# A change to a kernel

A Trainium2 kernel in raw Bass. Each change is traced through the code before it is run; then its result is given, and at the end why.

## The inputs

From the reference program:

~~~python
kernel_name = 'mk_sandwich_d1_jaxref_r4_6f48b5'
~~~

The reference program's inputs, by name, type and shape:

~~~text
L0_attn_x: float32 [4, 1024, 256]
L0_attn_w1: float32 [256, 256]
L0_attn_w2: float32 [256, 256]
L0_attn_w3: float32 [256, 256]
L0_attn_conv_w: float32 [256, 1, 3]
L0_attn_conv_b: float32 [256]
L0_attn_A_w: float32 [512, 256]
L0_attn_A_b: float32 [512]
L0_attn_B_w: float32 [512, 256]
L0_attn_B_b: float32 [512]
L0_attn_C_w: float32 [256, 512]
L0_attn_C_b: float32 [256]
L0_attn_D_w: float32 [256, 256]
L0_attn_D_b: float32 [256]
L0_attn_dl_w: float32 [512, 256]
L0_attn_dl_b: float32 [512]
L0_ffn_ln_gamma: float32 [256]
L0_ffn_ln_beta: float32 [256]
L0_ffn_router_w: float32 [256, 8]
L0_ffn_gate_up_w: float32 [8, 256, 2048]
L0_ffn_down_w: float32 [8, 1024, 256]
L0_ffn_shared_gate_up_w: float32 [256, 512]
L0_ffn_shared_down_w: float32 [256, 256]
~~~

## The kernel

This version passes the check below. Parts that the changes do not touch are left out, as marked.

~~~python
import concourse.bass as bass
from concourse import mybir
from contextlib import ExitStack
F32 = mybir.dt.float32
F32R = mybir.dt.float32r
I32 = mybir.dt.int32
ALU = mybir.AluOpType
ACT = mybir.ActivationFunctionType
AX = mybir.AxisListType
P = 128
B, L, D, H = 4, 1024, 256, 512
E, F, FS, K = 8, 1024, 256, 2
T = B * L
DC, HC, FC, SC = D // P, H // P, F // P, FS // P
HALF = 512
HT = HALF // P
LT = L // P
TT = T // P
# ... lines 19 to 23 left out
DD_AT = C_AT + HC * D
W_COLS = DD_AT + DC * D
W1_AT, W2_AT, W3_AT = 0, DC * D, 2 * DC * D
RT_AT = 3 * DC * D
F_COLS = RT_AT + DC * E
SGU_AT, SDN_AT = 0, DC * 2 * FS
S_COLS = SDN_AT + SC * D
V_CW, V_CB = 0, 3 * DC
V_AB = V_CB + DC
V_BB, V_DLB = V_AB + HC, V_AB + 2 * HC
V_CDB = V_DLB + HC
V_G, V_BE = V_CDB + 2 * DC, V_CDB + 3 * DC
V_COLS = V_BE + DC
G = 256
GT = G // P
NG = (T * K + E * (G - 1)) // G
CW = 4 * P + D
# ... lines 41 to 46 stand in the diff
        loaded = [ctx.enter_context(nc.semaphore(f"prep_loaded{i}")) for i in range(len(weights))]
        vec_loaded = ctx.enter_context(nc.semaphore("vec_loaded"))
        full_loaded = ctx.enter_context(nc.semaphore("full_loaded"))
# ... lines 50 to 70 left out
        def _(act):
            for n, (r, hi, lo, at, src, chunks) in enumerate(parts):
                cols = chunks * src.shape[1]
                act.wait_ge(loaded[n], 16)
                nc.scalar.activation(hi[:, at:at + cols], r[:, at:at + cols], ACT.Copy).then_inc(hi_ready, 1)
# ... lines 76 to 89 left out
        def _(pool):
            nc.gpsimd.memset(ident[:, :], 0.0).then_inc(made, 1)
            pool.wait_ge(made, 1)
            nc.gpsimd.affine_select(out=ident[:, :], in_=ident[:, :], compare_op=ALU.not_equal, fill=1.0,
# ... lines 94 to 102 left out
def mixer(nc, x, w_e, w_s, xs_dram, x1_dram, n_dram, pick, val, slot_f, fill, w_hi, w_lo, w_full, vec, ident, zeros, ones, neg_half, neg_one, eps):
    with ExitStack() as ctx:
        def sb(name, shape, dt=F32):
            return ctx.enter_context(nc.sbuf_tensor(name, shape, dt))
        def sem(name):
            return ctx.enter_context(nc.semaphore(name))
        x_in = sb("x_in", [P, LT, D])
# ... lines 110 to 120 left out
        h_hi = [sb(f"h_hi{i}", [P, HC, HALF], F32R) for i in range(2)]
        h_lo = [sb(f"h_lo{i}", [P, HC, HALF], F32R) for i in range(2)]
        s = sb("s", [P, DC, HALF])
# ... lines 124 to 130 stand in the diff
        ve = sb("ve", [P, LT])
        rs = sb("rs", [P, LT])
        nm = sb("nm", [P, LT])
# ... lines 134 to 142 left out
        nm4 = sb("nm4", [P, HT])
# ... lines 144 to 150 left out
        run_sum = sb("run_sum", [P, E, HT])
        count = sb("count", [P, E])
# ... lines 153 to 165 stand in the diff
        mv_ready, rs_ready, xn_ready = sem("mv_ready"), sem("rs_ready"), sem("xn_ready")
        t1_done, xt_ready = sem("t1_done"), sem("xt_ready")
# ... lines 168 to 177 left out
        mv2_ready, rs2_ready, yn_ready = sem("mv2_ready"), sem("rs2_ready"), sem("yn_ready")
        x1_ready, mv3_ready, rs4_ready, n2_ready = sem("x1_ready"), sem("mv3_ready"), sem("rs4_ready"), sem("n2_ready")
# ... lines 180 to 187 stand in the diff
        y_n = g[:, :, :].rearrange("p c l -> p (c l)").rearrange("p (t d) -> p t d", d=D)
        LINKS = 20 + 2 * K
# ... lines 190 to 192 left out
        counts = banks[5][:, HT * E:(HT + 2) * E]
        ORDER = {
            "tensor":
                "a2 d0.4' d1.11'' d1.0' d1.1' d1.2' d0.7' a3 d0.8' d0.9' d1.4' dl0 dl1 d0.11' dl2 dl3 "
                "b0 b1 dl4 b2 dl5 d1.7' b3 dl6 b4 d1.8' d0.0 b5 d0.1 dl7 b6 d0.2 b7 d1.9'",
            "scalar":
                "a1 abar7' w13' hi6' w14' hi7' d1.10'' w15' a2 d0.6' w0 d1.1' d0.16' w1 a3 d1.2' d0.7' w2 a4 d0.8' w3 "
                "a5 w4 d0.10' w5 exp0 ln0 exp1 ln1 d1.6' w6 exp2 exp3 w7 abar0 ln2 abar1 w8 d1.16' hi0 ln3 exp4 abar2 w9 "
                "hi1 abar3 ln4 exp5 hi2 w10 d1.7' exp6 hi3 ln5 ln6 w11 abar4 abar5 d1.8' w12 d0.1 exp7 hi4 abar6 hi5 "
                "ln7 d0.2",
            "vector":
                "a0 w12' cap7' scan6' da7' w13' d0.3' scan7' w14' d1.10'' d1.11'' w15' d0.5' d1.12'' d0.6' w0 w1 d1.3' "
# ... lines 205 to 212 stand in the diff
            for word in ORDER[name].split():
                stage = word.rstrip("'")
# ... lines 215 to 232 left out
            with eng.Fori(lags, B) as b:
                turn(b, 0, lags)
            for b in range(B, B + lags):
                turn(b, b - B + 1, lags)
# ... lines 237 to 239 left out
        def _(sp):
            def load_x(b):
                sp.dma_start(x_in[:, :, :], x[b, :, :].rearrange("(t p) d -> p t d", p=P)).then_inc(x_loaded, 16)
            def passed(semaphore, value):
                sp.wait_ge(semaphore, value)
                sp.sem_inc(sp_seen, 1)
            def rows_of(half):
                return slice(half * HALF, (half + 1) * HALF)
            def load_xr(b, half):
                k = b * 2 + half
                passed(x1_stored, k * 16 + 16)
                passed(n2_ready, k + 1)
                sp.dma_start(xr[:, :, :], x[b, rows_of(half), :].rearrange("(t p) d -> p t d", p=P)).then_inc(xr_loaded, 16)
            def store_x1(b, half):
                passed(x1_ready, b * 2 + half + 1)
# ... lines 255 to 275 stand in the diff
            load_x(1)
            for n in range(6, 12):
                next_chunk(0, n)
# ... lines 279 to 297 left out
            with sp.Fori(1, B - 1) as b:
                batch_dmas(b, False)
            batch_dmas(B - 1, True)
            load_xr(B - 1, 0)
            for n in range(12, 16):
                next_chunk(B - 1, n)
            store_x1(B - 1, 0)
            store_n(B - 1, 0)
            load_xr(B - 1, 1)
# ... lines 307 to 315 stand in the diff
                nc.tensor.matmul(out, hi, x_hi, start=first, stop=False)
                nc.tensor.matmul(out, hi, x_lo, start=False, stop=False)
                return nc.tensor.matmul(out, lo, x_hi, start=False, stop=last)
            def full(out, w, x, first, last):
                return nc.tensor.matmul(out, w, x, start=first, stop=last)
            def a_stage(b, a):
                if a == 2:
                    pe.wait_ge(xn_ready, b + 1)
                    pe.wait_ge(bx_ready, b * NU + 2)
                    for n in range(4):
                        half, c = n // 2, n % 2
                        for t in range(HT):
                            i = nc.tensor.transpose(banks[n][:, t * P:(t + 1) * P],
                                                    x_in[:, half * HT + t, c * P:(c + 1) * P], ident[:, :])
                        i.then_inc(t1_done, 1)
                if a == 3:
                    for n in range(4):
# ... lines 333 to 335 left out
                        for c in range(DC):
                            i = full(banks[n][:, :], W(w_full, W1_AT, c, D, o * P), xt[:, c, cols], c == 0, c == DC - 1)
                        i.then_inc(u_done, 1)
            def dl_a(b, n):
# ... lines 340 to 344 left out
                for at, bank, done, free in ((DL_AT, n % 2, dl_done, delta_ready), (A_AT, 2 + n % 2, a_done, da_ready)):
                    pe.wait_ge(free, b * NU + n + 1)
                    for c in range(DC):
                        i = product(banks[bank][:, :], W(w_hi, at, c, H, j * P), W(w_lo, at, c, H, j * P),
                                    xs_hi[:, c, cols], xs_lo[:, c, cols], c == 0, c == DC - 1)
                    i.then_inc(done, 1)
            def b_unit(b, n):
# ... lines 352 to 354 left out
                for c in range(DC):
                    i = product(banks[4][:, :], W(w_hi, B_AT, c, H, j * P), W(w_lo, B_AT, c, H, j * P),
# ... lines 357 to 363 left out
            def d_stage(k, half, d):
                if d in (0, 1):
# ... lines 366 to 369 left out
                    out = banks[6 + o][:, :]
                    for c in range(DC):
                        product(out, W(w_hi, DD_AT, c, D, o * P), W(w_lo, DD_AT, c, D, o * P),
# ... lines 373 to 375 left out
                    for c in range(HC):
                        i = product(out, W(w_hi, C_AT, c, D, o * P), W(w_lo, C_AT, c, D, o * P),
                                    h_hi[half][:, c, :], h_lo[half][:, c, :], False, c == HC - 1)
                    i.then_inc(s_done, 1)
                if d == 2:
                    pe.wait_ge(s_ready, 2 * k + 2)
                    for o in range(DC):
                        for c in range(DC):
                            i = full(banks[6 + o][:, :], W(w_full, W2_AT, c, D, o * P), s[:, c, :], c == 0, c == DC - 1)
                        i.then_inc(g_done, 1)
                if d == 4:
                    pe.wait_ge(z_ready, k + 1)
                    for t in range(HT):
                        at = (t % 2) * D
                        out = banks[6 + t // 2][:, at:at + D]
                        toks = slice(t * P, (t + 1) * P)
                        for c in range(DC):
                            full(out, g[:, c, toks], W(w_full, W3_AT, c, D, 0, D), c == 0, False)
                        for c in range(DC):
                            part = banks[6 + t // 2][:, at + c * P:at + (c + 1) * P]
                            i = full(part, s[:, c, toks], ident[:, :], False, c == DC - 1)
                        i.then_inc(w3_done, 1)
                if d in (7, 8):
                    c = d - 7
                    if c == 0:
                        pe.wait_ge(n2_ready, k + 2)
                        pe.wait_ge(slots_ready, k + 1)
# ... lines 403 to 409 stand in the diff
                    for t in range(HT):
                        toks = slice(t * P, (t + 1) * P)
                        for c in range(DC):
                            i = full(banks[5][:, t * E:(t + 1) * E], xnt[:, c, toks], W(w_full, RT_AT, c, E, 0, E),
                                     c == 0, c == DC - 1)
                    i.then_inc(logits_done, 1)
                if d == 11:
                    pe.wait_ge(counted, k + 1)
                    if isinstance(k, int) and k == 0:
# ... lines 419 to 423 left out
        def _(act):
# ... lines 425 to 429 left out
            def a_stage(b, a):
                if a == 1:
                    act.wait_ge(rs_ready, b + 1)
                    for t in range(LT):
                        i = nc.scalar.activation(x_in[:, t, :], x_in[:, t, :], ACT.Identity, bias=nm[:, t:t + 1],
                                                 scale=rs[:, t:t + 1])
                    i.then_inc(xn_ready, 1)
                if a == 2:
                    if not (isinstance(b, int) and b == 0):
                        act.wait_ge(xs_lo_ready, b)
                    for n in range(4):
                        half, c = n // 2, n % 2
                        act.wait_ge(t1_done, b * 4 + n + 1)
                        nc.scalar.activation(xt[:, c, half * HALF:(half + 1) * HALF], banks[n][:, :],
                                             ACT.Copy).then_inc(xt_ready, 1)
                if a == 3:
                    act.wait_ge(cv_ready, b * 2 + 2)
                    for n in range(4):
                        half, o = n // 2, n % 2
                        act.wait_ge(u_done, b * 4 + n + 1)
                        nc.scalar.activation(u[:, o, 1 + half * HALF:1 + (half + 1) * HALF],
                                             banks[n][:, :], ACT.Copy).then_inc(u_copied, 1)
                if a == 4:
                    for o in range(DC):
                        act.wait_ge(u_copied, b * 4 + 3 + o)
                        nc.scalar.activation(cv[:, o, :], u[:, o, 1:L + 1], ACT.Identity,
                                             bias=vec[:, V_CB + o:V_CB + o + 1],
                                             scale=vec[:, V_CW + 3 * o + 1:V_CW + 3 * o + 2]).then_inc(cv0_ready, 1)
                if a == 5:
# ... lines 459 to 462 left out
                    for o in range(DC):
                        act.wait_ge(silu_ready, b * 2 + o + 1)
                        nc.scalar.activation(xs_hi[:, o, :], cv[:, o, :], ACT.Copy).then_inc(xs_hi_ready, 1)
            def c_stage(b, kind, n):
                if kind != "hi":
                    take_table("exp_ln")
                if kind == "exp":
# ... lines 470 to 472 left out
                    nc.scalar.activation(delta[:, n % 2, :], banks[n % 2][:, :], ACT.Exp,
                                         bias=vec[:, V_DLB + j:V_DLB + j + 1]).then_inc(exp_ready, 1)
                if kind == "ln":
                    act.wait_ge(capped, b * NU + n + 1)
                    nc.scalar.activation(delta[:, n % 2, :], delta[:, n % 2, :], ACT.Ln, bias=1.0).then_inc(ln_ready, 1)
# ... lines 478 to 481 left out
                if kind == "hi":
                    half, j = UNITS[n]
                    act.wait_ge(h_ready, b * NU + n + 1)
                    nc.scalar.activation(h_hi[half][:, j, :], h[:, n % 2, :], ACT.Copy).then_inc(h_hi_ready, 1)
            def d_stage(k, half, d):
                if d == 1:
                    act.wait_ge(w3_done, k * 4 + 4)
                    for o in range(DC):
                        act.wait_ge(s_done, 2 * k + o + 3)
                        bank = banks[6 + o]
                        nc.scalar.activation(s[:, o, :], bank[:, :], ACT.Identity, bias=cdb[:, o:o + 1]).then_inc(s_ready, 1)
                if d == 2:
                    take_table("silu")
                    if not (isinstance(k, int) and k == 0):
                        act.wait_ge(x1_ready, k)
                    for o in range(DC):
                        act.wait_ge(g_done, 2 * k + o + 1)
                        nc.scalar.activation(g[:, o, :], banks[6 + o][:, :], ACT.Silu).then_inc(g_ready, 1)
                if d == 6:
                    act.wait_ge(rs2_ready, k + 1)
                    for t in range(HT):
                        i = nc.scalar.activation(y_n[:, t, :], banks[6 + t // 2][:, (t % 2) * D:(t % 2 + 1) * D],
                                                 ACT.Identity, bias=nm2[:, t:t + 1], scale=rs2[:, t:t + 1])
# ... lines 505 to 515 stand in the diff
                    c = d - 7
                    act.wait_ge(t2_done, 2 * k + c + 1)
                    nc.scalar.activation(xnt[:, c, :], banks[5][:, :], ACT.Identity,
                                         bias=vec[:, V_BE + c:V_BE + c + 1],
                                         scale=vec[:, V_G + c:V_G + c + 1]).then_inc(xnt_ready, 1)
                if d == 10:
                    take_table("exp_ln")
# ... lines 523 to 530 stand in the diff
            def moments(source, stats, out, n, order, count, ready):
                for t in range(n):
                    i = nc.vector.bn_stats(stats[:, t, :], source(t))
                i.then_inc(order, 1)
                dve.wait_ge(order, count)
                dve.sem_inc(stats_seen, 1)
# ... lines 537 to 556 left out
            def c_stage(b, kind, n):
# ... lines 558 to 561 left out
                if kind == "da":
                    dve.wait_ge(ln_ready, b * NU + n + 1)
                    nc.vector.scalar_tensor_tensor(out=delta[:, n % 2, :], in0=banks[n % 2][:, :],
# ... lines 565 to 568 left out
                    nc.vector.scalar_tensor_tensor(out=decay[:, n % 2, :], in0=banks[2 + n % 2][:, :],
                                                   scalar=vec[:, V_AB + j:V_AB + j + 1], in1=delta[:, n % 2, :],
                                                   op0=ALU.add, op1=ALU.mult).then_inc(da_ready, 1)
                if kind == "scan":
# ... lines 573 to 582 left out
                    nc.vector.scalar_tensor_tensor(out=bx[:, :], in0=banks[4][:, :],
# ... lines 584 to 589 left out
            def d_stage(k, half, d):
# ... lines 591 to 593 left out
                out = lambda t: banks[6 + t // 2][:, (t % 2) * D:(t % 2 + 1) * D]
# ... lines 595 to 597 left out
                if d == 6:
                    dve.wait_ge(yn_ready, k + 2)
                    dve.wait_ge(xr_loaded, k * 16 + 16)
                    nc.vector.tensor_tensor(xr[:, :, :], xr[:, :, :], y_n[:, :, :], ALU.add).then_inc(x1_ready, 1)
                    dve.wait_ge(x1_ready, k + 1)
                    moments(lambda t: xr[:, t, :], st2[:, HT:, :], mv2[:, HT:, :], HT, d_order, k * 2 + 2, mv3_ready)
                tiles = bass.ds(k * HT, HT)
# ... lines 605 to 609 left out
                if d == 10:
                    l = banks[5][:, 0:HT * E].rearrange("p (t e) -> p t e", e=E)
# ... lines 612 to 614 left out
                if d == 11:
# ... lines 616 to 619 left out
                    for m in range(K):
# ... lines 621 to 635 left out
                if d == 12:
# ... lines 637 to 641 left out
                    link(nc.vector.tensor_tensor(run_sum[:, :, :], run_sum[:, :, :],
                                                 offset[:, :].unsqueeze(2).to_broadcast([P, E, HT]), ALU.add), 19)
                    for m in range(K):
# ... lines 645 to 651 stand in the diff
            nc.vector.tensor_tensor(cdb[:, :], vec[:, V_CDB:V_CDB + DC], vec[:, V_CDB + DC:V_CDB + 2 * DC],
                                    ALU.add).then_inc(start_made, 1)
# ... lines 654 to 658 left out
            dve.sem_inc(slots_ready, 1)
            dve.sem_inc(yn_ready, 1)
            dve.sem_inc(route_steps, 1)
            dve.sem_inc(delta_ready, 2)
            dve.sem_inc(da_ready, 2)
            dve.sem_inc(bx_ready, 2)
            dve.sem_inc(cv_ready, 2)
# ... lines 666 to 672 stand in the diff
        def _(pool):
            def chain(order, first, steps):
# ... lines 675 to 700 left out
            def d_stage(k, half, d):
# ... lines 702 to 707 left out
                if d == 6:
                    var = mv2[:, HT:2 * HT, 1]
                    pool.wait_ge(mv3_ready, k + 1)
                    chain(pool_d, k * 11 + 3, [(ve3[:, :], var, eps[:, 0:HT], ALU.add),
# ... lines 712 to 717 left out
                                              (nm4[:, :], mv2[:, HT:2 * HT, 0], rs4[:, :], ALU.mult),
                                              (nm4[:, :], nm4[:, :], neg_one[:, 0:HT], ALU.mult)]).then_inc(rs4_ready, 1)
                if d >= 12:
                    t = d - 12
                    if t == 0:
                        pool.wait_ge(slots_ready, k + 2)
# ... lines 724 to 731 stand in the diff
                                    base=0, pattern=[[1, P]], channel_multiplier=-1).then_inc(before_made, 1)
            pool.sem_inc(h_lo_ready, 2)
# ... lines 734 to 742 stand in the diff
    return dram.rearrange("b l d -> (b l) d").rearrange("(c t p) d -> c p t d", t=TC, p=P)
def plan(nc, shared, s_hi, s_lo, xs_dram, pick, val, slot_f, fill, slot, weight, group_expert, group_change, group_row, zeros, tables):
    with ExitStack() as ctx:
        def sb(name, shape, dt=F32):
            return ctx.enter_context(nc.sbuf_tensor(name, shape, dt))
        def sem(name):
            return ctx.enter_context(nc.semaphore(name))
        raw_s = sb("raw_s", [P, S_COLS])
        start_row, limits, group_no, number = tables
        end_row = sb("end_row", [P, E], I32)
# ... lines 753 to 771 left out
        def _(sp):
# ... lines 773 to 776 left out
            for e in range(E):
                row = sp.value_load(end_row[0:1, e:e + 1], min_val=e * CAP, max_val=e * CAP + T)
                sp.dma_start(xs_dram[bass.ds(row, G), :].rearrange("(p m) d -> p (m d)", p=P),
                             zeros[:, 0:GT * D]).then_inc(ends_cleared, 16)
            sp.wait_ge(ends_cleared, 16 * E)
        @block.scalar
        def _(act):
            for n, (at, src, chunks) in enumerate(shared):
                cols = slice(at, at + chunks * src.shape[1])
                act.wait_ge(loaded[n], 16)
                nc.scalar.activation(s_hi[:, cols], raw_s[:, cols], ACT.Copy).then_inc(s_hi_ready, 1)
# ... lines 788 to 794 left out
        def _(dve):
# ... lines 796 to 826 left out
            for k in range(K):
# ... lines 828 to 831 left out
            nc.vector.tensor_copy(slot[:, :, :], slot_f[:, :, :])
            link(nc.vector.tensor_tensor(total[:, :], val[0][:, :], val[1][:, :], ALU.add))
            link(nc.vector.reciprocal(total[:, :], total[:, :]))
            for k in range(K):
                nc.vector.tensor_tensor(weight[:, :, k], val[k][:, :], total[:, :], ALU.mult)
def experts(nc, w_s, xs_dram, y_dram, group_expert, group_change, group_row, vec, ident):
    with ExitStack() as ctx:
        def sb(name, shape, dt=F32):
            return ctx.enter_context(nc.sbuf_tensor(name, shape, dt))
        def sem(name):
            return ctx.enter_context(nc.semaphore(name))
        LAG = 3
        w = sb("w_ring", [P, FC, 2 * CW], F32R)
        e_hi, e_lo = w[:, :, 0:CW], w[:, :, CW:2 * CW]
        rows = sb("x_rows", [P, 2, GT, D])
# ... lines 847 to 852 left out
        y = sb("y", [P, 2, GT, D])
# ... lines 854 to 857 left out
        loaded = [sem(f"chunk_loaded{f}") for f in range(FC)]
# ... lines 859 to 872 left out
        def _(sp):
            def load_rows(g, par):
                row = sp.value_load(group_row[0:1, bass.ds(g, 1)], min_val=0, max_val=E * CAP - G)
                sp.dma_start(rows[:, par, :, :], xs_dram[bass.ds(row, G), :].rearrange("(t p) d -> p t d", p=P)
                             ).then_inc(rows_loaded[par], 16)
            def load_chunk(g, f, e, new):
                sp.wait_ge(down_done, g * FC + f + 1)
# ... lines 880 to 884 left out
            def turn(g, par):
                e = sp.value_load(group_expert[0:1, bass.ds(g, 1)], min_val=0, max_val=E - 1)
                new = sp.value_load(group_change[0:1, bass.ds(g, 1)], min_val=0, max_val=1)
                for f in range(FC):
                    load_chunk(g, f, e, new)
                    if f == 1:
                        if not (isinstance(g, int) and g == 0):
                            sp.wait_ge(x_turned, g * DC + DC)
                        load_rows(g + 1, 1 - par)
                        if not (isinstance(g, int) and g < 2):
# ... lines 895 to 907 left out
        def _(pe):
            def turn_rows(g, par, c):
                if c == 0:
                    pe.wait_ge(rows_loaded[par], (g_half(g, par)) * 16 + 16)
                pe.wait_ge(x_f_ready, g * DC + c + 1)
                for t in range(GT):
                    i = nc.tensor.transpose(x_ps[:, t * P:(t + 1) * P], rows[:, par, t, c * P:(c + 1) * P], ident[:, :])
                i.then_inc(x_turned, 1)
            def gate_up(g, par, f):
# ... lines 917 to 919 left out
                pe.wait_ge(h_ready, g * FC + f + 1)
# ... lines 921 to 928 left out
            def down(g, par, f):
                pe.wait_ge(h_lo_ready, g * FC + f + 1)
                if f == 0:
                    pe.wait_ge(y_ready, g + 1)
                for t in range(GT):
                    toks = slice(t * P, (t + 1) * P)
                    out = down_ps[par][t][:, 0:D]
                    nc.tensor.matmul(out, hg_hi[:, f % 4, toks], e_hi[:, f, 4 * P:CW], start=f == 0, stop=False)
                    nc.tensor.matmul(out, hg_hi[:, f % 4, toks], e_lo[:, f, 4 * P:CW], start=False, stop=False)
                    i = nc.tensor.matmul(out, hg_lo[:, f % 4, toks], e_hi[:, f, 4 * P:CW], start=False, stop=f == FC - 1)
                i.then_inc(down_done, 1)
            def turn(g, par):
                for f in range(FC):
# ... lines 942 to 944 left out
                    elif not (isinstance(g, int) and g == 0):
                        down(g - 1, 1 - par, FC + f - LAG)
# ... lines 947 to 951 left out
            for f in range(FC - LAG, FC):
                down(NG - 1, (NG - 1) % 2, f)
        @block.scalar
        def _(act):
            def rows_hi(g, par, c):
                act.wait_ge(x_turned, g * DC + c + 1)
                nc.scalar.activation(xg_hi[:, par, c, :], x_ps[:, 0:G], ACT.Identity,
                                     bias=vec[:, V_BE + c:V_BE + c + 1],
                                     scale=vec[:, V_G + c:V_G + c + 1]).then_inc(x_hi_ready, 1)
                nc.scalar.activation(xg_f[:, c, :], x_ps[:, 0:G], ACT.Identity,
                                     bias=vec[:, V_BE + c:V_BE + c + 1],
                                     scale=vec[:, V_G + c:V_G + c + 1]).then_inc(x_f_ready, 1)
            def h_high(g, f):
                act.wait_ge(h_ready, g * FC + f + 1 + 2)
                nc.scalar.activation(hg_hi[:, f % 4, :], gate[:, f % 4, :], ACT.Copy).then_inc(h_hi_ready, 1)
            def turn(g, par):
                for f in range(FC):
                    if f >= 1:
                        h_high(g, f - 1)
                    elif not (isinstance(g, int) and g == 0):
                        h_high(g - 1, FC - 1)
                    act.wait_ge(clipped, g * FC + f + 1)
# ... lines 974 to 976 left out
            act.sem_inc(down_done, FC)
# ... lines 978 to 980 left out
            h_high(NG - 1, FC - 1)
        @block.vector
        def _(dve):
# ... lines 984 to 987 left out
            def copy_y(g, par):
                dve.wait_ge(down_done, (g + 1) * FC + FC)
                dve.wait_ge(y_stored[par], (g_half(g, par)) * 16 + 16)
                for t in range(GT):
                    i = nc.vector.tensor_copy(y[:, par, t, :], down_ps[par][t][:, 0:D])
                i.then_inc(y_ready, 1)
            def h_low(g, f):
                dve.wait_ge(h_hi_ready, g * FC + f + 1)
                nc.vector.tensor_tensor(hg_lo[:, f % 4, :], gate[:, f % 4, :], hg_hi[:, f % 4, :],
                                        ALU.subtract).then_inc(h_lo_ready, 1)
            def turn(g, par):
                for f in range(FC):
                    dve.wait_ge(gu_done, g * FC + f + 1)
# ... lines 1001 to 1004 left out
                    elif not (isinstance(g, int) and g == 0):
                        h_low(g - 1, FC - 1)
                    dve.wait_ge(silu_ready, g * FC + f + 1)
                    nc.vector.tensor_tensor(gate[:, f % 4, :], gu_ps[f % 2][:, G:2 * G], gate[:, f % 4, :],
                                            ALU.mult).then_inc(h_ready, 1)
                    if f == LAG and not (isinstance(g, int) and g == 0):
# ... lines 1011 to 1013 left out
            dve.sem_inc(x_f_ready, 1)
            dve.sem_inc(h_ready, 2)
            dve.sem_inc(y_ready, 2)
            for par in range(2):
                dve.sem_inc(y_stored[par], 16)
# ... lines 1019 to 1021 left out
            h_low(NG - 1, FC - 1)
            copy_y(NG - 1, 0)
def g_half(g, par):
    if isinstance(g, int):
        return g // 2
    return (g - par) // 2
def combine(nc, y_dram, n_dram, x1_dram, out, slot, weight, s_hi, s_lo, vec, ident, neg_half, eps):
    with ExitStack() as ctx:
        def sb(name, shape, dt=F32):
            return ctx.enter_context(nc.sbuf_tensor(name, shape, dt))
        def sem(name):
            return ctx.enter_context(nc.semaphore(name))
        x1 = sb("c_x1", [P, 2, TC, D])
        n_rows = sb("c_n", [P, 2, TC, D])
        ye = sb("c_ye", [P, 2, TC, K, D])
        acc = sb("c_acc", [P, 2, TC, D])
# ... lines 1038 to 1071 left out
        def _(sp):
            def load_n(c, par):
                sp.dma_start(n_rows[:, par, :, :], token_rows(n_dram)[c, :, :, :]).then_inc(n_loaded[par], 16)
# ... lines 1075 to 1085 left out
            def x1_next(c, par):
                sp.wait_ge(stored[par], g_half(c, par) * 16 + 16)
# ... lines 1088 to 1104 left out
        def _(pool):
# ... lines 1106 to 1112 left out
            for c in range(NC):
                if c >= 2:
                    pool.wait_ge(mixed, c - 1)
                for t in range(TC):
                    for k in range(K):
                        nc.gpsimd.indirect_dma_start(
                            out=ye[:, c % 2, t, k, :], out_offset=None, in_=y_dram,
                            in_offset=bass.IndirectOffsetOnAxis(ap=slot[:, c * TC + t, k:k + 1], axis=0)
# ... lines 1121 to 1125 left out
        def _(pe):
            def turned(c, par):
                pe.wait_ge(n_loaded[par], g_half(c, par) * 16 + 16)
                pe.wait_ge(nt_hi_ready, c * DC + DC)
                pe.wait_ge(nt_f_ready, c * DC + DC)
                for f in range(DC):
                    for t in range(TC):
                        i = nc.tensor.transpose(nt_ps[f][:, t * P:(t + 1) * P], n_rows[:, par, t, f * P:(f + 1) * P],
                                                ident[:, :])
# ... lines 1135 to 1146 left out
            def down(c):
                pe.wait_ge(mixed_one, c + 1)
                pe.wait_ge(hid_lo_ready, c + 1)
                for t in range(TC):
                    toks = slice(t * P, (t + 1) * P)
                    out_ps = down_ps[t // 2][:, (t % 2) * D:(t % 2 + 1) * D]
                    for f in range(SC):
                        cols = slice(SDN_AT + f * D, SDN_AT + (f + 1) * D)
# ... lines 1155 to 1170 left out
        def _(act):
            def turned(c):
                for f in range(DC):
# ... lines 1174 to 1177 left out
                    nc.scalar.activation(nt_hi[:, f, :], nt_ps[f][:, :], ACT.Identity, bias=b, scale=g).then_inc(nt_hi_ready, 1)
                    nc.scalar.activation(nt_f[:, f, :], nt_ps[f][:, :], ACT.Identity, bias=b, scale=g).then_inc(nt_f_ready, 1)
# ... lines 1180 to 1183 left out
            def hidden_high(c):
                act.wait_ge(down_done, c + 1)
                act.wait_ge(hid_ready, c * SC + SC + SC)
                nc.scalar.activation(hid_hi[:, :, :], gate[:, :, :], ACT.Copy).then_inc(hid_hi_ready, 1)
# ... lines 1188 to 1194 left out
            act.sem_inc(nt_hi_ready, DC)
            act.sem_inc(nt_f_ready, DC)
# ... lines 1197 to 1202 left out
        def _(dve):
# ... lines 1204 to 1206 left out
            def clip(c, f):
                dve.wait_ge(gate_done, c * SC + f + 1)
                if f == 0 and not (isinstance(c, int) and c == 0):
# ... lines 1210 to 1218 left out
            def mix(c, par, m):
                if m == 0:
                    dve.wait_ge(out_ready, c + 1)
                    dve.wait_ge(down_done, c + 2)
                    dve.wait_ge(gathered[par], g_half(c, par) * 16 * TC * K + 16 * TC * K)
                for t in range(TC):
                    before = down_ps[t // 2][:, (t % 2) * D:(t % 2 + 1) * D] if m == 0 else acc[:, par, t, :]
                    j = nc.vector.scalar_tensor_tensor(out=acc[:, par, t, :], in0=ye[:, par, t, m, :],
                                                       scalar=weight[:, bass.ds(c * TC + t, 1), m:m + 1].rearrange("p t k -> p (t k)"),
                                                       in1=before, op0=ALU.mult, op1=ALU.add)
                j.then_inc(mixed_one if m == 0 else mixed, 1)
            def stats(c, par):
# ... lines 1231 to 1235 left out
                dve.sem_inc(seen, 1)
# ... lines 1237 to 1245 left out
            def finish(c, par):
                dve.wait_ge(normed, c + 1)
                dve.wait_ge(x1_loaded[par], g_half(c, par) * 16 + 16)
# ... lines 1249 to 1268 left out
            dve.sem_inc(mixed_one, 1)
            dve.sem_inc(out_ready, 2)
            dve.sem_inc(hid_ready, SC)
            dve.sem_inc(up_done, SC)
            dve.sem_inc(down_done, 1)
# ... lines 1274 to 1283 left out
def program(nc, d, out):
    scratch = lambda name, shape: nc.dram_tensor(name, shape, F32, kind="Internal").ap()
    x1_dram = scratch("x1_scratch", (B, L, D))
    n_dram = scratch("n_scratch", (B, L, D))
    xs_dram = scratch("xs_scratch", (E * CAP, D))
    y_dram = scratch("y_scratch", (NG * G, D))
    w_s = scratch("w_split", (E, FC, P, 2 * CW))
    with ExitStack() as ctx:
        def sb(name, shape, dt=F32):
            return ctx.enter_context(nc.sbuf_tensor(name, shape, dt))
        vec = sb("vec", [P, V_COLS])
        slot = sb("slot", [P, TT, K], I32)
# ... lines 1296 to 1304 left out
        ident = sb("ident", [P, P])
# ... lines 1306 to 1345 left out
~~~

## The check

Each version is built for the chip and then run in the instruction-level simulator with its race detector on. The run must end, and the outputs must be finite and agree with the reference within bounds. A version can fail by a data race, a semaphore race, a deadlock, NaN or inf, wrong values, a read of memory that it has not written, or a refusal by the build. The simulator fills memory that was never written with NaN and refuses most reads of bytes that still belong to an earlier tile.

## Change 1, to the kernel above

~~~diff
--- before.py
+++ after.py
@@ -41,6 +41,7 @@
 MAXG = T // G + 1
 CAP = T + G
 WB = E * FC // B
+WS = 4
 def split_weights(nc, weights, full, consts, w_hi, w_lo, w_full, vec, ident, zeros, ones, neg_half, neg_one, eps, tables):
     with ExitStack() as ctx:
         raw = ctx.enter_context(nc.sbuf_tensor("raw_w", [P, W_COLS], F32))
@@ -124,7 +125,7 @@
         g = sb("g", [P, DC, HALF])
         xr = sb("xr", [P, HT, D])
         xnt = sb("xnt", [P, DC, HALF])
-        n2 = sb("n2", [P, HT, D])
+        n2 = sb("n2", [P, 2, HT, D])
         cdb = sb("cdb", [P, DC])
         st = sb("st", [P, LT, 6])
         mv = sb("mv", [P, LT, 2])
@@ -153,13 +154,14 @@
         offset = sb("offset", [P, E])
         before = sb("before", [P, P])
         slot_half = sb("slot_half", [P, HT, K])
-        slot_now = sb("slot_now", [P, HT, K], I32)
-        e_raw = sb("e_raw", [P, 2, CW])
-        e_high = sb("e_high", [P, 2, CW])
+        slot_now = sb("slot_now", [P, 2, HT, K], I32)
+        e_raw = sb("e_raw", [P, WS, CW])
+        e_high = sb("e_high", [P, WS, CW])
         banks = [ctx.enter_context(nc.psum_tensor(f"bank{i}", [P, HALF], F32)) for i in range(8)]
         x_loaded = sem("x_loaded")
         xr_loaded = sem("xr_loaded")
-        x1_stored, n_stored, scattered = sem("x1_stored"), sem("n_stored"), sem("scattered")
+        x1_stored = sem("x1_stored")
+        n_stored, scattered = [sem(f"n_stored{i}") for i in range(2)], [sem(f"scattered{i}") for i in range(2)]
         stats_seen, sp_seen = sem("stats_seen"), sem("sp_seen")
         a_order, d_order, start_made = sem("a_order"), sem("d_order"), sem("start_made")
         pool_a, pool_d = sem("pool_a"), sem("pool_d")
@@ -180,8 +182,8 @@
         t2_done, xnt_ready, logits_done = sem("t2_done"), sem("xnt_ready"), sem("logits_done")
         shifted, probs_exp, counted = sem("shifted"), sem("probs_exp"), sem("counted")
         counts_done, route_steps, slots_ready = sem("counts_done"), sem("route_steps"), sem("slots_ready")
-        e_raw_loaded = [sem(f"e_raw_loaded{i}") for i in range(2)]
-        e_stored = [sem(f"e_split_stored{i}") for i in range(2)]
+        e_raw_loaded = [sem(f"e_raw_loaded{i}") for i in range(WS)]
+        e_stored = [sem(f"e_split_stored{i}") for i in range(WS)]
         e_hi_made, e_lo_made = sem("e_hi_made"), sem("e_lo_made")
         pool_seen, before_set, before_made = sem("pool_seen"), sem("before_set"), sem("before_made")
         block = ctx.enter_context(nc.Block())
@@ -205,8 +207,8 @@
                 "w2 a4 w3 d0.10' w4 a6 d0.11' w5 cap0 d1.5' da0 cap1 w6 d0.12' da1 cap2 w7 d1.6' cap3 scan0 w8 da2 scan1 "
                 "cap4 da3 w9 scan2 da4 w10 scan3 cap5 cap6 w11 da5 scan4 da6 scan5",
             "gpsimd":
-                "a0 lo5' lo6' lo7' d0.5' d1.12'' d1.13'' d1.14'' d1.15'' d0.6' d1.5' d0.12' d0.13' d0.14' "
-                "d0.15' d1.6' lo0 lo1 lo2 lo3 lo4",
+                "a0 lo5' lo6' lo7' d0.5' d0.6' d1.12'' d1.13'' d1.14'' d1.15'' d1.5' d1.6' d0.12' lo0 d0.13' lo1 "
+                "d0.14' lo2 d0.15' lo3 lo4",
         }
         def run(eng, name, a_stage, c_stage, d_stage, w_stage=None):
             order = []
@@ -255,21 +257,23 @@
                 sp.dma_start(x1_dram[b, rows_of(half), :].rearrange("(t p) d -> p t d", p=P), xr[:, :, :]).then_inc(x1_stored, 16)
             def store_n(b, half):
                 passed(n2_ready, b * 2 + half + 2)
-                sp.dma_start(n_dram[b, rows_of(half), :].rearrange("(t p) d -> p t d", p=P), n2[:, :, :]).then_inc(n_stored, 16)
+                sp.dma_start(n_dram[b, rows_of(half), :].rearrange("(t p) d -> p t d", p=P), n2[:, half, :, :]).then_inc(n_stored[half], 16)
             def load_raw(b, n):
-                sp.dma_start(e_raw[:, n % 2, :], w_e[b * 2 + n // FC, n % FC, :, :]).then_inc(e_raw_loaded[n % 2], 16)
+                b, n = b + n // WB, n % WB
+                sp.dma_start(e_raw[:, n % WS, :], w_e[b * 2 + n // FC, n % FC, :, :]).then_inc(e_raw_loaded[n % WS], 16)
             def next_chunk(b, n):
+                if not (isinstance(b, int) and b * WB + n + WS - 1 >= B * WB):
+                    if not (isinstance(b, int) and b * WB + n == 0):
+                        slot = (n + WS - 1) % WS
+                        sp.wait_ge(e_stored[slot], b * (WB // WS * 32) + (n + WS - 1) // WS * 32)
+                    load_raw(b, n + WS - 1)
                 sp.wait_ge(e_lo_made, b * WB + n + 1)
                 to = w_s[b * 2 + n // FC, n % FC, :, :]
-                sp.dma_start(to[:, 0:CW], e_high[:, n % 2, :]).then_inc(e_stored[n % 2], 16)
-                sp.dma_start(to[:, CW:2 * CW], e_raw[:, n % 2, :]).then_inc(e_stored[n % 2], 16)
-                if isinstance(b, int) and b * WB + n == B * WB - 1:
-                    return
-                if not (isinstance(b, int) and b * WB + n == 0):
-                    sp.wait_ge(e_stored[(n + 1) % 2], b * (WB // 2 * 32) + (n + 1) // 2 * 32)
-                load_raw(b + (n + 1) // WB, (n + 1) % WB)
+                sp.dma_start(to[:, 0:CW], e_high[:, n % WS, :]).then_inc(e_stored[n % WS], 16)
+                sp.dma_start(to[:, CW:2 * CW], e_raw[:, n % WS, :]).then_inc(e_stored[n % WS], 16)
             load_x(0)
-            load_raw(0, 0)
+            for n in range(WS - 1):
+                load_raw(0, n)
             for n in range(6):
                 next_chunk(0, n)
             passed(t1_done, 4)
@@ -307,9 +311,10 @@
             store_x1(B - 1, 1)
             store_n(B - 1, 1)
             sp.wait_ge(x1_stored, 16 + 32 * B)
-            sp.wait_ge(n_stored, 16 + 32 * B)
-            for i in range(2):
-                sp.wait_ge(e_stored[i], 32 * B * WB // 2)
+            for half in range(2):
+                sp.wait_ge(n_stored[half], 16 * B)
+            for i in range(WS):
+                sp.wait_ge(e_stored[i], 32 * B * WB // WS)
         @block.tensor
         def _(pe):
             def product(out, hi, lo, x_hi, x_lo, first, last):
@@ -403,7 +408,7 @@
                     else:
                         pe.wait_ge(xnt_ready, 2 * k + 1)
                     for t in range(HT):
-                        i = nc.tensor.transpose(banks[5][:, t * P:(t + 1) * P], n2[:, t, c * P:(c + 1) * P], ident[:, :])
+                        i = nc.tensor.transpose(banks[5][:, t * P:(t + 1) * P], n2[:, half, t, c * P:(c + 1) * P], ident[:, :])
                     i.then_inc(t2_done, 1)
                 if d == 9:
                     pe.wait_ge(xnt_ready, 2 * k + 2)
@@ -505,11 +510,11 @@
                     i.then_inc(yn_ready, 1)
                 if d == 16:
                     act.wait_ge(rs4_ready, k + 1)
-                    act.wait_ge(n_stored, k * 16 + 16)
-                    if not (isinstance(k, int) and k == 0):
-                        act.wait_ge(scattered, k * 16 * HT * K)
+                    if not (isinstance(k, int) and k < 2):
+                        act.wait_ge(n_stored[half], g_half(k, half) * 16)
+                        act.wait_ge(scattered[half], g_half(k, half) * 16 * HT * K)
                     for t in range(HT):
-                        i = nc.scalar.activation(n2[:, t, :], xr[:, t, :], ACT.Identity, bias=nm4[:, t:t + 1],
+                        i = nc.scalar.activation(n2[:, half, t, :], xr[:, t, :], ACT.Identity, bias=nm4[:, t:t + 1],
                                                  scale=rs4[:, t:t + 1])
                     i.then_inc(n2_ready, 1)
                 if d in (7, 8):
@@ -523,8 +528,8 @@
                     act.wait_ge(shifted, k + 1)
                     nc.scalar.activation(prob[:, :, :], prob[:, :, :], ACT.Exp).then_inc(probs_exp, 1)
             def w_stage(b, n):
-                act.wait_ge(e_raw_loaded[n % 2], b * (WB // 2 * 16) + n // 2 * 16 + 16)
-                nc.scalar.activation(e_high[:, n % 2, :].bitcast(F32R), e_raw[:, n % 2, :], ACT.Copy).then_inc(e_hi_made, 1)
+                act.wait_ge(e_raw_loaded[n % WS], b * (WB // WS * 16) + n // WS * 16 + 16)
+                nc.scalar.activation(e_high[:, n % WS, :].bitcast(F32R), e_raw[:, n % WS, :], ACT.Copy).then_inc(e_hi_made, 1)
             run(act, "scalar", a_stage, c_stage, d_stage, w_stage)
         @block.vector
         def _(dve):
@@ -645,7 +650,7 @@
                         link(nc.vector.tensor_tensor(score[:, :, :], pick[m][:, tiles, :],
                                                      run_sum[:, :, :].rearrange("p e t -> p t e"), ALU.mult), 20 + 2 * m)
                         link(nc.vector.tensor_reduce(slot_half[:, :, m:m + 1], score[:, :, :], AX.X, ALU.add), 21 + 2 * m)
-                    nc.vector.tensor_copy(slot_now[:, :, :], slot_half[:, :, :]).then_inc(slots_ready, 1)
+                    nc.vector.tensor_copy(slot_now[:, half, :, :], slot_half[:, :, :]).then_inc(slots_ready, 1)
                     nc.vector.tensor_copy(slot_f[:, tiles, :], slot_half[:, :, :])
             for pad in (0, L + 1):
                 nc.vector.memset(u[:, :, pad:pad + 1], 0.0)
@@ -666,7 +671,7 @@
             dve.sem_inc(n2_ready, 1)
             def w_stage(b, n):
                 dve.wait_ge(e_hi_made, b * WB + n + 1)
-                nc.vector.tensor_tensor(e_raw[:, n % 2, :], e_raw[:, n % 2, :], e_high[:, n % 2, :],
+                nc.vector.tensor_tensor(e_raw[:, n % WS, :], e_raw[:, n % WS, :], e_high[:, n % WS, :],
                                         ALU.subtract).then_inc(e_lo_made, 1)
             run(dve, "vector", a_stage, c_stage, d_stage, w_stage)
         @block.gpsimd
@@ -724,8 +729,8 @@
                         pool.sem_inc(pool_seen, 1)
                     for m in range(K):
                         nc.gpsimd.indirect_dma_start(
-                            out=xs_dram, out_offset=bass.IndirectOffsetOnAxis(ap=slot_now[:, t, m:m + 1], axis=0),
-                            in_=n2[:, t, :], in_offset=None).then_inc(scattered, 16)
+                            out=xs_dram, out_offset=bass.IndirectOffsetOnAxis(ap=slot_now[:, half, t, m:m + 1], axis=0),
+                            in_=n2[:, half, t, :], in_offset=None).then_inc(scattered[half], 16)
             nc.gpsimd.memset(before[:, :], 1.0).then_inc(before_set, 1)
             pool.wait_ge(before_set, 1)
             nc.gpsimd.affine_select(out=before[:, :], in_=before[:, :], compare_op=ALU.is_gt, fill=0.0,
@@ -734,9 +739,9 @@
             pool.sem_inc(s_done, 2)
             pool.sem_inc(w3_done, 4)
             pool.sem_inc(x1_stored, 16)
-            pool.sem_inc(n_stored, 16)
             run(pool, "gpsimd", a_stage, c_stage, d_stage)
-            pool.wait_ge(scattered, 2 * B * 16 * HT * K)
+            for half in range(2):
+                pool.wait_ge(scattered[half], B * 16 * HT * K)
 TC = 4
 NC = TT // TC
 def token_rows(dram):
~~~

### Trace

1. Diff in order.
   - `WS = 4` is added.
   - `n2` becomes [P,2,HT,D] and `slot_now` [P,2,HT,K].
   - `e_raw` and `e_high` grow to four slots of 768 columns.
   - `n_stored` and `scattered` split per half; `e_raw_loaded` and `e_stored` become four each.
   - The gpsimd order moves d0.6' before d1.12'', d1.6' before d0.12', and interleaves lo0 to lo2 with the scatters.
   - `store_n`, `load_raw`, `next_chunk`, the start and the end of the sync queue are rewritten.
   - PE transposes read `n2[:, half]`; scalar d16 waits on two-back counts.
   - `w_stage` on scalar and vector uses `% WS`; `slot_now` and the scatters use `half`.
   - The initial `sem_inc(n_stored, 16)` goes, and the final pool wait is per half.

2. Does the weight ring load into the right slot? WB = 8*8/4 = 16. Start: chunks 0, 1, 2 go to slots 0, 1, 2. `next_chunk(0,0)` loads chunk 3 into slot 3 without a wait, its first use. `next_chunk(0,1)`: slot 0, waits `e_stored[0]` >= 32, chunk 0's two stores. Middle, b=1 n=5: chunk 24, slot 0, wait 128+64 = 192; chunks 0,4,...,20 are six, 6*32 = 192. b=2 n=15: `n + WS - 1` = 18, becoming b=3, n=2, chunk 50, slot 2, wait 256+128 = 384 = 12*32. Last: b=3 n=12 loads chunk 63; n=13 gives 64 >= 64 and skips. The counts agree.

3. Can the wait hang? At chunk n it needs the stores of chunk n-1, which the preceding `next_chunk` issued. The following `e_lo_made` wait needs chunk n, loaded three calls earlier or at the start. Nothing later is awaited.

4. Is overwriting a slot safe? Scalar writes `e_high[n%4]` after `e_raw_loaded[n % WS]` reaches b*64 + n//4*16 + 16, so after the load of chunk n, which was issued after both stores of n-4 finished. The vector subtraction comes after `e_hi_made`, the stores after `e_lo_made`. One load per slot semaphore is in flight: the next waits for e_stored, downstream of the scalar wait. Two stores share `e_stored[slot]`, but the awaited value is the full total. The Trainium skill's DMA page warns that partial increments of two DMAs can fill a count; a full total cannot be met early. End: 32*64/4 = 512 per slot, 16 chunks of 32. This holds.

5. `n2` overwriting: scalar d16 waits `n_stored[half]` >= `g_half(k, half) * 16` and `scattered[half]` >= `g_half * 128`, except at k < 2. k=2: 16 and 128, the store and the eight scatters of k=0. k=3: the same for k=1. k=7: 48 and 384, from k=1, 3, 5. For symbolic k, `g_half` gives (k-half)//2. PE's reads of k-2 closed earlier: scalar d7/d8 waits t2_done for them and stands before. The old initial 16 is gone, and the final `16 * B` = 64 per half equals four stores.

6. Could a later increment meet these waits? The store and scatters of k follow the n2 they read, which follows the wait. The per-half semaphores therefore hold only k-2 and earlier.

7. `slot_now[:, half]` is rewritten by vector d12 at k. Is the scatter of k-2 done with the offsets? That d12 follows logits of k, hence PE transposes, hence n2_ready, hence d16's scattered wait for the same half. Closed by `act.wait_ge(scattered[half], ...)`.

8. Scatters of k-1 and k can now overlap into `xs_dram`. Is that a new kind of overlap? Eight scatters of one k were already in flight together without order, with different slots. Rows are distinct since run_sum and offset give each assignment its place. `slots_ready` k+2 still precedes each group.

9. Pool reorder, deadlock. Turn t: d0.6' has k=2t-2, d1.12'' has 2t-3, d1.6' 2t-1, d0.12' 2t-2. Scalar d1.16' (2t-1) needs scatters of 2t-3, issued in the same turn before d1.6'. Scalar d0.16' (2t-2) needs scatters of 2t-4, which are d0.12' to d0.15' of turn t-1, among lo0 to lo3; those need scalar hi0 to hi2 of turn t-1, earlier in scalar order. Pool d0.6' waits mv3 from vector d0.6', which follows vector d1.12''; neither needs pool d1.12''. Pool d1.6' waits vector d1.6', which needs xr_loaded and yn; PE d1.7' waits `slots_ready`, from vector d12, not from scatters. No cycle appears. Any waiter on `pool_seen` is in left-out lines.

10. Pool reorder, lost order. Earlier, d1.6' followed pool's wait for slots of k-1, which implied scalar had read `rs4` and `nm4`. Now d1.6' comes first: can it overwrite them during d0.16'? Pool waits mv3_ready 2t; vector d1.6' waits xr_loaded for k=2t-1; `load_xr` has `passed(n2_ready, k + 1)`. With one initial increment, that means n2 of k-1 finished, so scalar's reads did. The same holds for d0.6' at k=2t-2. At k=0, n2_ready 1 suffices, with no earlier reader. `mv2[:, HT:]` is likewise rewritten only after xr_loaded.

11. Chain counters: `chain(pool_d, k * 11 + 3, ...)` needs d5, d6 of successive k in sequence. New order is d0.5', d0.6', d1.5', d1.6', the same sequence as before. lo order is still 0 to 4, then 5' to 7'.

12. Operands: offset AP `slot_now[:, half, t, m:m + 1]` is [P,1] int32; `n2[:, half, t, :]` is [P,256]; the transposes stay [P,128] into bank 5. `half` already indexes the list `h_hi[half]`, so it is a Python int. `g_half` is a module function, defined before the call. Semaphores rise by six.

13. Space: growth is 4096 + 32 + 6144 + 6144 = 16416 bytes per partition. The printed large buffers leave no certain excess, but lines 110 to 120 and 1306 to 1345 are left out, so the total cannot be formed. This stays an open risk for the build, against about 208 KiB usable.

14. Weighing: no printed line gives a race, hang or stale read. The riskiest new access is pool's earlier write of `rs4` and `nm4`, closed by `passed(n2_ready, k + 1)` in `load_xr`; next is the `n2` reuse, closed by the two waits in d16. The remaining doubt is SBUF space. The forecast is that the version passes.

Verdict before the run: it passes the check (chance of passing: 82 in 100).

### Result

The version passed the check. It also gave the right result on a Trainium2 chip.

## Why change 1 passed

A near version failed with a data race:

~~~text
RaceCondition: Single-core race (core 0)
WRITE(slot_now) without proper synchronization with prior op READ(slot_now) that updates scattered to 16, but this WRITE only waited on scattered >= 0.
Prior Instruction I-4253 :  PL DMACopy out=[dt.float32@xs_scratch_set:[[256, 34816], [1, 256]]] in=[dt.float32@n2_set:[[2048, 128], [1, 256]], dt.int32@slot_now_set:[[8, 128], [1, 1]], R[Pool_last_index_4251]] queue=qPoolDynamic mode=Copy oob_is_err=True cce_op=AluOpType.bypass single_packet=False ant_dge_precooked=False  update:S[scattered]+=16
[cut]
~~~

From that version to this one (the hunks that bear on the fault; 7 others are left out):

~~~diff
--- before.py
+++ after.py
@@ -154,11 +155,12 @@
         before = sb("before", [P, P])
         slot_half = sb("slot_half", [P, HT, K])
-        slot_now = sb("slot_now", [P, HT, K], I32)
-        e_raw = sb("e_raw", [P, 2, CW])
-        e_high = sb("e_high", [P, 2, CW])
+        slot_now = sb("slot_now", [P, 2, HT, K], I32)
+        e_raw = sb("e_raw", [P, WS, CW])
+        e_high = sb("e_high", [P, WS, CW])
         banks = [ctx.enter_context(nc.psum_tensor(f"bank{i}", [P, HALF], F32)) for i in range(8)]
         x_loaded = sem("x_loaded")
         xr_loaded = sem("xr_loaded")
-        x1_stored, n_stored, scattered = sem("x1_stored"), sem("n_stored"), sem("scattered")
+        x1_stored = sem("x1_stored")
+        n_stored, scattered = [sem(f"n_stored{i}") for i in range(2)], [sem(f"scattered{i}") for i in range(2)]
         stats_seen, sp_seen = sem("stats_seen"), sem("sp_seen")
         a_order, d_order, start_made = sem("a_order"), sem("d_order"), sem("start_made")
@@ -507,6 +512,6 @@
                     act.wait_ge(rs4_ready, k + 1)
                     if not (isinstance(k, int) and k < 2):
-                        act.wait_ge(n_stored, k * 16)
-                        act.wait_ge(scattered, k * 16 * HT * K - 16 * HT * K)
+                        act.wait_ge(n_stored[half], g_half(k, half) * 16)
+                        act.wait_ge(scattered[half], g_half(k, half) * 16 * HT * K)
                     for t in range(HT):
                         i = nc.scalar.activation(n2[:, half, t, :], xr[:, t, :], ACT.Identity, bias=nm4[:, t:t + 1],
@@ -646,5 +651,5 @@
                                                      run_sum[:, :, :].rearrange("p e t -> p t e"), ALU.mult), 20 + 2 * m)
                         link(nc.vector.tensor_reduce(slot_half[:, :, m:m + 1], score[:, :, :], AX.X, ALU.add), 21 + 2 * m)
-                    nc.vector.tensor_copy(slot_now[:, :, :], slot_half[:, :, :]).then_inc(slots_ready, 1)
+                    nc.vector.tensor_copy(slot_now[:, half, :, :], slot_half[:, :, :]).then_inc(slots_ready, 1)
                     nc.vector.tensor_copy(slot_f[:, tiles, :], slot_half[:, :, :])
             for pad in (0, L + 1):
@@ -725,6 +730,6 @@
                     for m in range(K):
                         nc.gpsimd.indirect_dma_start(
-                            out=xs_dram, out_offset=bass.IndirectOffsetOnAxis(ap=slot_now[:, t, m:m + 1], axis=0),
-                            in_=n2[:, half, t, :], in_offset=None).then_inc(scattered, 16)
+                            out=xs_dram, out_offset=bass.IndirectOffsetOnAxis(ap=slot_now[:, half, t, m:m + 1], axis=0),
+                            in_=n2[:, half, t, :], in_offset=None).then_inc(scattered[half], 16)
             nc.gpsimd.memset(before[:, :], 1.0).then_inc(before_set, 1)
             pool.wait_ge(before_set, 1)
~~~

The riskiest access is vector stage d12 rewriting the int32 offsets in `slot_now` while an earlier half's indirect DMAs may still read them.

In the near version `n2` already had two halves, so d16 waited only for `scattered` at `k * 16 * HT * K - 16 * HT * K`, and not at all for k < 2. `slot_now` still had one copy. At k=1, d12 could therefore overwrite the offsets that the k=0 scatters were reading. The message names this pair: a WRITE of `slot_now` against a Pool DMACopy reading it, with only `scattered >= 0` waited on. The one-back wait of the original kernel, `act.wait_ge(scattered, k * 16 * HT * K)`, had protected the single copy.

Here `slot_now[:, half, :, :]` alternates, so k writes where k-2 was read. Before that, d16 passes `act.wait_ge(scattered[half], g_half(k, half) * 16 * HT * K)`: 128 at k=2 is exactly the eight scatters of k=0, and 384 at k=7 those of k=1, 3 and 5. d12 follows through `n2_ready`, the transposes and the logits.

Rule, from the message: an overwrite by a compute engine must be ordered after the DMA read's completion. The DMA page adds that only the full count means completion.

The trace in hindsight. The forecast was right. Step 7 decided it: it asked whether the k-2 scatters are done with `slot_now` and closed that with the d16 wait; step 5's counts 16, 128, 48 and 384 recount correctly. Step 14 ranked the writes of `rs4` and `nm4` and the reuse of `n2` as the riskiest and did not name `slot_now`, the access that raced in the near version. The pass settles the space doubt of step 13, whose growth of 16416 bytes recounts, and for this run the missing cycle of step 9. Step 7's link from logits to d12, step 8's distinct rows and step 9's waiters on `pool_seen` rest partly on left-out lines.

To carry over. When a buffer feeding a DMA is doubled and its wait relaxed from one back to two back, check that every other buffer which that DMA reads and which is rewritten each half, the offset table included, is doubled too and indexed by the same half, or keeps its one-back wait.
